# A change to a kernel

A Trainium2 kernel in Tile. Each change is traced through the code before it is run; then its result is given, and at the end why.

## The inputs

The reference program's inputs, by name, type and shape:

~~~text
L0_attn_hidden_states: float32 [4, 512, 1024]
L0_attn_Wq: float32 [1024, 1024]
L0_attn_Wk: float32 [1024, 1024]
L0_attn_Wv: float32 [1024, 1024]
L0_attn_Wo: float32 [1024, 1024]
L0_ffn_weight: float32 [1024, 1024]
L0_ffn_bias: float32 [1024]
L0_ffn_gate_w: float32 [8, 1024]
L0_ffn_in_channel_scale: float32 [8, 1024]
L0_ffn_out_channel_scale: float32 [8, 1024]
~~~

## The kernel

This version passes the check below. Parts that the changes do not touch are left out, as marked.

~~~python
from contextlib import ExitStack
import numpy as np
import concourse.bass as bass
import concourse.tile as tile
from concourse import mybir
from concourse.masks import make_identity
from concourse._compat import with_exitstack
F32 = mybir.dt.float32
F32R = mybir.dt.float32r
AF = mybir.ActivationFunctionType
ALU = mybir.AluOpType
AX = mybir.AxisListType
PE = mybir.EngineType.PE
DVE = mybir.EngineType.DVE
ACT = mybir.EngineType.Activation
PSUM = bass.MemoryType.PSUM
DRAM = bass.MemoryType.DRAM
B, S, E = 4, 512, 1024
H, D = 16, 64
NE = 8
P = 128
NT = B * S
NC = E // P
NPAIR = H // 2
NGRP = NPAIR // 2
TPB = S // P
HALF = 512
TH = S // 2
MASK_VAL = -1000000000.0
EPS = 1e-05
SCALE = 0.125
T_BANKS = [
    [(0, 0, i) for i in range(4)],
    [(1, 0, i) for i in range(4)],
    [(0, 1, 1), (0, 1, 2), (0, 1, 3), (0, 3, 3)],
    [(1, 1, 1), (1, 1, 2), (1, 1, 3), (1, 3, 3)],
    [(0, 2, 2), (0, 2, 3), (1, 2, 2), (1, 2, 3)],
]
def t_place(h, j):
    return [(h, 0), (2 + h, 0), (4, 256 * h), (2 + h, 384)][j]
@with_exitstack
# ... lines 42 to 56 left out
):
    nc = tc.nc
    ctx.enter_context(tc.manual_schedule(engines={PE}))
    cp = ctx.enter_context(tc.tile_pool(name="const", bufs=1))
    st = ctx.enter_context(tc.tile_pool(name="stats", bufs=4))
    sgp = ctx.enter_context(tc.tile_pool(name="sign", bufs=1))
    dp = ctx.enter_context(tc.tile_pool(name="spill", bufs=1, space=DRAM))
    ident = cp.tile([P, P], F32, name="ident")
    make_identity(nc, ident)
    mask = cp.tile([P, P], F32, name="mask")
    nc.gpsimd.memset(mask, 0.0)
    nc.gpsimd.affine_select(
        out=mask,
        in_=mask,
        compare_op=ALU.is_ge,
        fill=MASK_VAL,
# ... lines 73 to 76 left out
    eps = cp.tile([P, 1], F32, name="eps")
    nc.gpsimd.memset(eps, EPS)
    warm = cp.tile([P, 1], F32, name="warm")
    nc.scalar.activation(warm, eps, AF.Sqrt)
    gw = cp.tile([P, NC, 32], F32, name="gw")
    nc.gpsimd.memset(gw, 0.0)
    isc = cp.tile([P, E], F32R, name="isc")
    osc = cp.tile([P, E], F32R, name="osc")
    high = cp.tile([P, 8], F32, name="high")
# ... lines 86 to 96 left out
    row_kind = cp.tile([P, 3], F32, name="row_kind")
    xn_d = dp.tile([B, TPB, P, E], F32, name="xn_d")
    at_d = dp.tile([B, TPB, P, E], F32, name="at_d")
    rt_d = dp.tile([B, TPB, 32, P], F32, name="rt_d")
    sg = {n: sgp.tile([P, E], F32R, name=f"sg{n}") for n in range(NC - 1)}
    actx, pctx = ExitStack(), ExitStack()
    xp = ctx.enter_context(tc.tile_pool(name="xn", bufs=2))
    xip = ctx.enter_context(tc.tile_pool(name="xin", bufs=2))
    rtp = ctx.enter_context(tc.tile_pool(name="rt", bufs=2))
    ring = ctx.enter_context(tc.tile_pool(name="ring", bufs=4, space=PSUM))
    def right(*a, **k):
        return actx.enter_context(tc.tile_pool(*a, side="right", **k))
    def left(*a, **k):
        return pctx.enter_context(tc.tile_pool(*a, **k))
    qk = right(name="qkv", bufs=4)
    pp = right(name="probs", bufs=2)
    ptp = right(name="probsT", bufs=1)
    ps_sc = right(name="ps_sc", bufs=2, space=PSUM)
    fp = left(name="forms", bufs=1)
    wp = left(name="w", bufs=3)
    tmp = left(name="tmp", bufs=2)
    tabs = left(name="tables", bufs=1)
    cos_sb = tabs.tile([P, S], F32, name="cos_sb")
    sin_sb = tabs.tile([P, S], F32, name="sin_sb")
    def bank(name):
        return ring.tile([P, S], F32, tag="r", name=name)
    def tp_bank(name):
        return bank(name).rearrange("p (t q) -> p t q", t=TPB)
    X, xin = {}, {}
    X1 = xp.tile([P, TPB, E], F32, tag="X", name="x_0")
    def load_x(b, t):
        if b == 0:
            xt = X1[:, t, :]
        else:
            xt = xip.tile([P, E], F32, tag="x", name=f"x_{b}_{t}")
        nc.sync.dma_start(out=xt, in_=x[(b * TPB + t) * P : (b * TPB + t + 1) * P, :])
        xin[b, t] = xt
    BN, MV = {}, {}
    def half_statistics(b, t, j):
        if j == 0:
            BN[b, t] = st.tile([P, 2, 6], F32, tag="bn", name=f"bn_{b}_{t}")
        tc.keep_in_program_order(
            nc.vector.bn_stats(BN[b, t][:, j, :], xin[b, t][:, j * HALF : (j + 1) * HALF])
        )
    def deviation(b, t):
        stats = BN[b, t]
        mv = st.tile([P, 2], F32, tag="mv", name=f"mv_{b}_{t}")
        nc.vector.bn_aggr(mv, stats)
        std = st.tile([P, 1], F32, tag="std", name=f"std_{b}_{t}")
        nc.scalar.activation(std, mv[:, 1:2], AF.Sqrt, bias=eps)
        MV[b, t] = mv, std
    def normalize(b, t):
        xt = xin[b, t]
        mv, std = MV[b, t]
        rstd = st.tile([P, 1], F32, tag="rstd", name=f"rstd_{b}_{t}")
        nc.vector.reciprocal(rstd, std)
        nc.vector.tensor_scalar(xt, xt, mv[:, 0:1], rstd, op0=ALU.subtract, op1=ALU.mult)
    def layernorm(b, t):
        half_statistics(b, t, 0)
        half_statistics(b, t, 1)
        deviation(b, t)
        normalize(b, t)
    def transpose_x(b, t, g):
        if b not in X:
            X[b] = xp.tile([P, NC, S], F32, tag="X", name=f"X_{b}")
        tp = tp_bank(f"xtp_{b}_{t}_{g}")
        for j in range(4):
            c = 4 * g + j
            nc.tensor.transpose(tp[:, j, :], xin[b, t][:, c * P : (c + 1) * P], ident)
        dst = X[b][:, 4 * g : 4 * g + 4, t * P : (t + 1) * P]
        if (g == 0 and b > 0) or (g == 1 and (b, t) == (0, TPB - 1)):
            nc.vector.tensor_copy(dst, tp)
        else:
            nc.scalar.copy(dst, tp)
        if g == 1:
            nc.sync.dma_start(
                out=xn_d[b, t].rearrange("p (c q) -> p c q", c=NC),
                in_=X[b][:, :, t * P : (t + 1) * P],
            )
    W, Q, K, V = {}, {}, {}, {}
# ... lines 177 to 182 left out
    def load_half_w(key, i):
        if i == 0:
            W[key] = wp.tile([P, 2, NC, P], F32, tag="w", name="w_%d_%d_%d" % key)
        nc.sync.dma_start(
            out=W[key][:, i].rearrange("p c n -> p (c n)"),
            in_=wqk[key[1], key[2]][:, i * E : (i + 1) * E],
        )
    waiting = [(key, i) for key in keys for i in range(2) if key[2] == 2 or i == 0]
    def load_w():
# ... lines 192 to 195 left out
        if m < 2:
            W[key] = wp.tile([P, 2, NC, P], F32, tag="w", name=f"w_{b}_{g}_{m}")
            nc.sync.dma_start(out=W[key].rearrange("p i c n -> p (i c n)"), in_=wqk[g, m])
        else:
            W[key, i] = wp.tile([P, NC, 2 * P], F32, tag="w", name=f"w_{b}_{g}_{m}_{i}")
# ... lines 201 to 203 left out
    SF, TF = {}, {}
    def quarters_w(key):
        if key[2] < 2:
            w = W[key]
            return w[:, 0, :4, :], w[:, 0, 4:, :], w[:, 1, :4, :], w[:, 1, 4:, :]
        w, v = W[key, 0], W[key, 1]
        return w[:, :4, :], w[:, 4:, :], v[:, :4, :], v[:, 4:, :]
    def quarters_x(b):
        t = X[b]
        return t[:, :4, :TH], t[:, :4, TH:], t[:, 4:, :TH], t[:, 4:, TH:]
    def form_w(key, n):
# ... lines 215 to 220 left out
        else:
            cols = 2 * P if n == 3 else P
            f = fp.tile([P, 4 * cols], F32, tag=f"S{n}", name="S%d_%d_%d_%d" % (n, *key))
# ... lines 224 to 232 left out
    def form_x(b, n):
        b11, b12, b21, b22 = quarters_x(b)
        if n > 1:
            f = fp.tile([P, 4, TH], F32, tag=f"T{n}", name=f"T{n}_{b}")
        elif b < B - 1:
            f = sgp.tile([P, 4, TH], F32, tag="last", name=f"T1_{b}")
# ... lines 239 to 248 left out
    def rotary(u, m, c):
        sc = SCALE if m == 0 else 1.0
        rot = qk.tile([P, S], F32, tag=f"rot{m}", name="rot%d_%d_%d_%d" % (m, *u))
        sw = tmp.tile([P, S], F32, tag="sw", name="sw%d_%d_%d_%d" % (m, *u))
        for r in range(0, P, 64):
            nc.scalar.activation(sw[r : r + 32, :], c[r + 32 : r + 64, :], AF.Copy, scale=sc)
            nc.scalar.activation(sw[r + 32 : r + 64, :], c[r : r + 32, :], AF.Copy, scale=sc)
        nc.vector.scalar_tensor_tensor(rot, c, sc, cos_sb, op0=ALU.mult, op1=ALU.mult)
        nc.gpsimd.tensor_tensor(sw, sw, sin_sb, op=ALU.mult)
        nc.gpsimd.tensor_tensor(rot, rot, sw, op=ALU.add)
        (Q, K)[m][u] = rot
    def project_qk(key):
        b, g, m = key
        pos = keys.index(key)
        after = keys[pos + 1] if pos + 1 < len(keys) else None
        a11, a12, a21, a22 = quarters_w(key)
        b11, b12, b21, b22 = quarters_x(b)
        un = "%d_%d_%d" % key
        c = [tmp.tile([P, S], F32, tag="c", name=f"c_{un}_{i}") for i in range(2)]
        def product(ps, wq, xq):
            for k in range(4):
                nc.tensor.matmul(
                    ps, lhsT=wq[:, k, :], rhs=xq[:, k, :], start=(k == 0), stop=(k == 3)
                )
                yield
        def halves(n):
            ps = bank(f"pj_{un}_{n}")
            return ps, ps[:, :TH], ps[:, TH:]
        def part(n):
            return tmp.tile([P, TH], F32, tag=f"part{n}", name=f"part_{un}_{n}", bufs=1)
        def add(out, ps, x):
            nc.vector.tensor_tensor(out, ps, x, op=ALU.add)
        _, p, r = halves(1)
        yield from product(p, a11, b11)
        yield from product(r, a12, b21)
        p1 = tmp.tile([P, S], F32, tag="part1", name=f"part_{un}_1", bufs=1)[:, :TH]
        nc.scalar.copy(p1, p)
        add(c[0][:, :TH], r, p1)
        if turn:
            rotary(*turn.pop(0))
        _, p, r = halves(2)
# ... lines 290 to 301 left out
        if pos:
            ps, p, r = halves(3)
            yield from product(r, SF[key, 1], TF[b, 1])
        else:
            ps, p, r = bank3
        if after:
# ... lines 308 to 311 left out
        p5 = tmp.tile([P, S], F32, tag="part1", name=f"part_{un}_5", bufs=1)[:, :TH]
        nc.scalar.copy(p5, r)
        nc.gpsimd.tensor_tensor(u2, u2, p5, op=ALU.add)
        nc.vector.tensor_tensor(
            c[1].rearrange("p (h n) -> p h n", h=2),
            ps.rearrange("p (h n) -> p h n", h=2),
            u3[:, None, :].to_broadcast((P, 2, TH)),
            op=ALU.add,
        )
        load_w()
        _, p, _ = halves(4)
        yield from product(p, SF[key, 4], b22)
        add(c[0][:, TH:], p, u2)
        if after and after[2] < 2:
            form_w(after, 4)
# ... lines 327 to 329 left out
    def project_v(key):
        b, g, _ = key
        pos = keys.index(key)
        after = keys[pos + 1] if pos + 1 < len(keys) else None
        a11, a12, a21, a22 = quarters_w(key)
        b11, b12, b21, b22 = quarters_x(b)
        un = "%d_%d_%d" % key
        for n in range(2):
            for i in range(2):
                V[b, g + n, i] = qk.tile(
                    [P, TPB, P], F32, tag="v", name=f"v_{b}_{g + n}_{i}", bufs=6
                )
        def product(n, wq, xq):
            ps = bank(f"pj_{un}_{n}").rearrange("p (t c) -> p t c", t=2)
            for j in range(2):
                for k in range(4):
# ... lines 346 to 354 left out
        PS = {}
        def quarter(n, i, h):
            return V[b, g + n, i][:, 2 * h : 2 * h + 2, :]
        def by_group(ps, n):
            return ps[:, :, n * P : (n + 1) * P]
        def part(n):
            p = tmp.tile([P, S], F32, tag="part1", name=f"part_{un}_{n}", bufs=1)
            p = p.rearrange("p (t c) -> p t c", t=2)
            nc.scalar.copy(p, PS[n])
            return p
        def add(out, ps, x):
            for n in range(2):
                nc.vector.tensor_tensor(
                    quarter(n, *out), by_group(PS[ps], n), x(n), op=ALU.add
                )
# ... lines 370 to 402 left out
        if after:
            form_w(after, 4)
    def projections(b):
        for key in keys:
            if key[0] == b:
                yield from (project_v if key[2] == 2 else project_qk)(key)
    turn = []
    PR, PT = {}, {}
    def probs(u, i):
        if i % 2:
            return PR[u, i]
        return PR[u, 0][:, :, P * i // 2 : P * i // 2 + (i + 1) * P]
    def scores(blocks):
        for u, i, ps in blocks:
            for h in range(2):
                r = h * D
                nc.tensor.matmul(
                    ps[:, h, :],
                    lhsT=Q[u][r : r + D, i * P : (i + 1) * P],
                    rhs=K[u][r : r + D, : (i + 1) * P],
                    start=True,
                    stop=True,
                )
        for u, i, ps in blocks:
            un = "%d_%d_%d" % u
            pt = probs(u, i)
            diag = ps[:, :, i * P : (i + 1) * P]
            nc.vector.tensor_tensor(
                diag, diag, mask[:, None, :].to_broadcast((P, 2, P)), op=ALU.add
            )
            nmx = st.tile([P, 2], F32, tag="nmx", name=f"nmx_{un}_{i}")
            nc.vector.tensor_reduce(nmx, ps, AX.X, ALU.max, negate=True)
            ssum = st.tile([P, 2], F32, tag="ssum", name=f"ssum_{un}_{i}")
            for h in range(2):
                nc.scalar.activation(
                    pt[:, h, :],
                    ps[:, h, :],
                    AF.Exp,
                    bias=nmx[:, h : h + 1],
                    accum_out=ssum[:, h : h + 1],
                )
            rs = st.tile([P, 2], F32, tag="rs", name=f"rs_{un}_{i}")
            nc.vector.reciprocal(rs, ssum)
            for h in range(2):
                nc.gpsimd.tensor_scalar(
                    pt[:, h, :], pt[:, h, :], rs[:, h : h + 1], 1.0,
                    op0=ALU.mult, op1=ALU.mult,
                )
    def sc_bank(u, n):
        return ps_sc.tile([P, 2, S], F32, tag="sc", name="sc_%d_%d_%d_%d" % (*u, n))
    def new_probs(u, n, cols, bufs):
        PR[u, n] = pp.tile(
            [P, 2, cols], F32, tag=f"p{n}", name="p%d_%d_%d_%d" % (n, *u), bufs=bufs
        )
    def scores_1(units):
        ps = sc_bank(units[0], 1)
        for u in units:
            new_probs(u, 1, 2 * P, 3)
        scores([(u, 1, ps[:, :, n * TH : (n + 1) * TH]) for n, u in enumerate(units)])
    def scores_3(units):
        for u in units:
            new_probs(u, 3, S, 2)
        scores([(u, 3, sc_bank(u, 3)) for u in units])
    def scores_02(units):
        blocks = []
        for u in units:
            new_probs(u, 0, S, 2)
            ps = sc_bank(u, 0)
            blocks += [(u, 2, ps[:, :, P:]), (u, 0, ps[:, :, :P])]
        scores(blocks)
    def transpose_p(u, n):
        un = "%d_%d_%d" % u
        if u not in PT:
            PT[u] = ptp.tile([P, 5, S], F32, tag="pT", name=f"pT_{un}")
        tp = tp_bank(f"ptp_{un}_{n}")
        for k, (h, j, i) in enumerate(T_BANKS[n]):
            nc.tensor.transpose(tp[:, k, :], probs(u, i)[:, h, j * P : (j + 1) * P], ident)
        dst = PT[u][:, n, :]
        src = tp.rearrange("p j q -> p (j q)")
        if n % 2:
            nc.vector.tensor_copy(dst, src)
        else:
            nc.scalar.copy(dst, src)
    def values(u):
        b, g, i = u
        pr = g + NGRP * i
        pv = bank("pv_%d_%d_%d" % u)
        for j in range(TPB):
            for h in range(2):
                r = h * D
                n, o = t_place(h, j)
                nc.tensor.matmul(
                    pv[r : r + D, j * P :],
                    lhsT=V[u][:, j, r : r + D],
                    rhs=PT[u][:, n, o : o + (TPB - j) * P],
                    start=(j == 0),
                    stop=(j == TPB - 1),
                )
        at = V[u].rearrange("p t c -> p (t c)")
        nc.vector.tensor_copy(at, pv)
        nc.sync.dma_start(
            out=at_d[b].rearrange("t p (c q) -> p t c q", c=NC)[:, :, pr, :],
            in_=at.rearrange("p (t q) -> p t q", t=TPB),
        )
    R = {}
    def router(b, step):
        if step == 0:
            lg = bank(f"lg_{b}")[:, :P]
            for c in range(NC):
                for t in range(TPB):
                    nc.tensor.matmul(
                        lg[32 * t : 32 * t + 32, :],
                        lhsT=gw[:, c, :],
                        rhs=X[b][:, c, t * P : (t + 1) * P],
                        start=(c == 0),
                        stop=(c == NC - 1),
                    )
            R["lg"] = st.tile([P, P], F32, tag="r", name=f"lgs_{b}", bufs=1)
            nc.scalar.copy(R["lg"], lg)
        elif step == 1:
            lt = bank(f"lt_{b}")[:, :P]
            nc.tensor.transpose(lt, R["lg"], ident)
            ltg = lt.rearrange("p (t e) -> p t e", e=32)[:, :, :NE]
            nmx = st.tile([P, TPB], F32, tag="rmx", name=f"rmx_{b}")
            nc.vector.tensor_reduce(nmx, ltg, AX.X, ALU.max)
            ex = st.tile([P, TPB, 32], F32, tag="r", name=f"rex_{b}", bufs=1)
            exv = ex[:, :, :NE]
            nc.vector.tensor_tensor(
                exv, ltg, nmx[:, :, None].to_broadcast((P, TPB, NE)), op=ALU.subtract
            )
            nc.scalar.activation(exv, exv, AF.Exp)
            ssum = st.tile([P, TPB], F32, tag="rsum", name=f"rsum_{b}")
            nc.vector.tensor_reduce(ssum, exv, AX.X, ALU.add)
            rs = st.tile([P, TPB], F32, tag="rrs", name=f"rrs_{b}")
            nc.vector.reciprocal(rs, ssum)
            nc.vector.tensor_tensor(
                exv, exv, rs[:, :, None].to_broadcast((P, TPB, NE)), op=ALU.mult
            )
            hi = st.tile([P, TPB, NE], F32R, tag="rhi", name=f"rhi_{b}", bufs=1)
            nc.vector.tensor_copy(hi, exv)
            hi = hi.bitcast(F32)
            for n in (3, 2):
                nc.vector.tensor_tensor(
                    ex[:, :, n * NE : (n + 1) * NE], exv, hi, op=ALU.subtract
                )
            for n in (1, 0):
                nc.vector.tensor_copy(ex[:, :, n * NE : (n + 1) * NE], hi)
            R["ex"] = ex
        else:
            rt = bank(f"rt_{b}")[:, :P]
            nc.tensor.transpose(rt, R["ex"].rearrange("p t e -> p (t e)"), ident)
            rT = st.tile([P, P], F32, tag="rT", name=f"rT_{b}", bufs=1)
            nc.vector.tensor_copy(rT, rt)
            for t in range(TPB):
                nc.sync.dma_start(out=rt_d[b, t], in_=rT[32 * t : 32 * t + 32, :])
    staged, scales, scales_done = {}, [], []
    def load_sign(n):
        staged[n] = xip.tile([P, E], F32, tag="x", name=f"wb_{n}")
        nc.sync.dma_start(out=staged[n], in_=wb[n // 4, n % 4])
    def load_scales(src):
        v = xip.tile([P, E], F32, tag="x", name="scales")
        nc.sync.dma_start(out=v, in_=src)
        scales.append(v)
    def split_scales(dst):
        v = scales.pop(0)
        h, low, sign = (row_kind[:, n : n + 1] for n in range(3))
        pin = tc.keep_in_program_order
        if not scales_done:
            pin(nc.vector.tensor_reduce(h, high, AX.X, ALU.max))
            pin(nc.vector.tensor_scalar(low, h, -1.0, 1.0, op0=ALU.mult, op1=ALU.add))
            pin(nc.vector.tensor_scalar(sign, h, 2.0, -1.0, op0=ALU.mult, op1=ALU.add))
        scales_done.append(dst)
        pin(nc.vector.tensor_copy(dst, v))
        pin(nc.vector.tensor_scalar(v, v, low, None, op0=ALU.mult))
        pin(
            nc.vector.scalar_tensor_tensor(
                dst, dst.bitcast(F32), sign, v, op0=ALU.mult, op1=ALU.add
            )
        )
    def make_sign(n):
        if n == NC - 1:
            sg[n] = sgp.tile([P, E], F32R, tag="last", name=f"sg{n}")
        for j in range(2):
            cols = slice(j * HALF, (j + 1) * HALF)
            wj, sj = staged[n][:, cols], sg[n][:, cols]
            tc.keep_in_program_order(nc.vector.tensor_scalar(sj, wj, 0.0, None, op0=ALU.is_lt))
            nc.vector.scalar_tensor_tensor(
                sj, wj, 0.0, sj.bitcast(F32), op0=ALU.is_gt, op1=ALU.subtract
            )
    pairs = [(b, t) for b in range(B) for t in range(TPB // 2)]
    XP, RT, HI, LO, Z = {}, {}, {}, {}, {}
    def load_xn(q):
        b, t = pairs[q]
        if q < 2:
            if q == 0:
                XP["first"] = xp.tile([P, 2, 2, NC, P], F32, tag="X", name="xp_01")
            XP[q] = XP["first"][:, q]
        else:
            XP[q] = xsp.tile([P, 2, NC, P], F32, tag="xp", name=f"xp_{q}")
        for i in range(2):
            nc.sync.dma_start(out=XP[q][:, i].rearrange("p c q -> p (c q)"), in_=xn_d[b, t + 2 * i])
        RT[q] = rtp.tile([P, 2, P], F32R, tag="rt", name=f"rt_{q}")
        for j in range(4):
# ... lines 606 to 609 left out
    def score_banks(name):
        both = [ps_sc.tile([P, 2, S], F32, tag="sc", name=f"{name}_{n}") for n in range(2)]
        return [both[n // 2][:, n % 2, :] for n in range(4)]
    def ring_banks(name):
        return [bank(f"{name}_{n}") for n in range(4)]
    def in_scales(q, banks=ring_banks):
        ps = [v.rearrange("p (r i q) -> p r i q", i=2, r=2) for v in banks(f"is_{q}")]
        for r in range(2):
            for j in range(4):
                rows, c = slice(32 * j, 32 * j + 32), 4 * r + j
                nc.tensor.matmul(
                    ps[j][:, r, :, :],
                    lhsT=isc[rows, c * P : (c + 1) * P],
                    rhs=RT[q][rows, :, :],
                    start=True,
                    stop=True,
                )
        by_j = XP[q].rearrange("p i (r j) q -> p i r j q", j=4)
# ... lines 628 to 630 left out
    def split(q, i):
        HI[q, i] = hl.tile([P, NC, P], F32R, tag="hi", name=f"hi_{q}_{i}")
        LO[q, i] = hl.tile([P, NC, P], F32R, tag="lo", name=f"lo_{q}_{i}")
        for c in range(0, NC, 4):
            xs, hi, lo = (v[:, c : c + 4, :] for v in (XP[q][:, i], HI[q, i], LO[q, i]))
            nc.scalar.copy(hi, xs)
            sub = nc.vector.tensor_tensor(lo, xs, hi.bitcast(F32), op=ALU.subtract)
            if q == 0:
                tc.keep_in_program_order(sub)
    z_place = {}
    def out_scales(q, banks=ring_banks):
        ps = banks(f"os_{q}")
        for n in range(4):
            i, k = n // 2, n % 2
            nc.tensor.matmul(
                ps[n],
                lhsT=RT[q][32 * n : 32 * n + 32, i, :],
                rhs=osc[32 * n : 32 * n + 32, k * HALF : (k + 1) * HALF],
                start=True,
                stop=True,
            )
        for n in range(4):
            i, k = n // 2, n % 2
            Z[q, i] = z_place[q % 2][i]
            nc.scalar.copy(Z[q, i][:, k * HALF : (k + 1) * HALF], ps[n])
    def keep_warm(n):
        idle = bank("idle")[:, :P]
        for _ in range(n):
            nc.tensor.transpose(idle, ident, ident)
# ... lines 660 to 666 left out
    waiting.pop(0)
    nc.sync.dma_start(out=gw[:, :, :NE], in_=gate_wT.rearrange("(c p) e -> p c e", p=P))
    load_w()
    load_w()
    nc.sync.dma_start(out=cos_sb, in_=cos)
    nc.sync.dma_start(out=sin_sb, in_=sin)
    fill = projections(0)
    with tc.manual_schedule(engines={DVE, ACT}):
        half_statistics(0, 0, 0)
        half_statistics(0, 0, 1)
        deviation(0, 0)
        for t in range(TPB):
            if t + 1 < TPB:
                half_statistics(0, t + 1, 0)
            else:
                form_w(keys[0], 3)
            normalize(0, t)
            transpose_x(0, t, 0)
            if t + 1 < TPB:
                half_statistics(0, t + 1, 1)
                deviation(0, t + 1)
# ... lines 688 to 694 left out
        form_w(keys[0], 1)
        form_x(0, 1)
        form_x(0, 2)
        form_w(keys[0], 2)
        form_x(0, 4)
        form_w(keys[0], 4)
    def attention_pieces(k, late):
        units = [(*groups[k], i) for i in range(2)]
        w, v = late
        def pt(u):
            return [lambda n=n: transpose_p(u, n) for n in range(5)] if u else []
        def with_values(scores_of, u):
            def both():
                scores_of(units)
                if u:
                    values(u)
            return both
        def wait():
            pass
        pieces = [
            *pt(w),
            with_values(scores_1, w),
            *pt(v),
            with_values(scores_3, v),
            wait,
            lambda: scores_02(units),
            wait,
            wait,
        ]
        return pieces, units
    def interleave(pieces, fill, n_fill):
        done = 0
        for n, piece in enumerate(pieces):
            piece()
            while done * len(pieces) < (n + 1) * n_fill:
                next(fill)
                done += 1
    late = None, None
    for k, (b, g) in enumerate(groups):
        pieces = []
        if k > 0:
            pieces, late = attention_pieces(k - 1, late)
        extra = []
        if g == 0:
            routing = [lambda n=n: router(b, n) for n in range(3)]
            if k == 0:
                nothing = lambda: None
                pieces = [
                    routing[0],
                    lambda: (load_scales(in_scale), load_scales(out_scale)),
                    routing[1],
                    nothing,
                    routing[2],
                    lambda: split_scales(isc),
                    nothing,
                    nothing,
                    nothing,
                ]
            else:
                if b < B - 1:
                    pieces.insert(7, routing[0])
                pieces.insert(10, routing[1])
                pieces.insert(13, routing[2])
        elif g == 1 and b + 1 < B:
            pieces.insert(12, lambda: [load_x(b + 1, t) for t in range(2)])
            if b == 0:
                pieces.insert(1, lambda: split_scales(osc))
        elif g > 1 and b + 1 < B:
            t0 = 2 * (g - 2)
            for t in range(t0, t0 + 2):
                layernorm(b + 1, t)
            extra = [
                lambda t=t, h=h: transpose_x(b + 1, t, h) for t in range(t0, t0 + 2) for h in range(2)
            ]
            if g == 2:
                extra.append(lambda: [load_x(b + 1, t) for t in (2, 3)])
        step = max(1, (len(pieces) + len(extra)) // (len(extra) + 1))
        for n, e in enumerate(extra):
            pieces.insert(min(len(pieces), (n + 1) * step + n), e)
        if len(pieces) > 18:
            pieces.append(lambda: None)
        if k in (5, 9, 12, 13):
            n = {5: 0, 9: 2, 12: 4, 13: 6}[k]
            pieces.insert(8, lambda: make_sign(n + 1))
            pieces.insert(4, lambda: make_sign(n))
            pieces.insert(0, lambda: (load_sign(n), load_sign(n + 1)))
        if b == B - 1:
            if g < 2:
                load_xn(g)
            if g in (1, 2):
                pieces.insert(3, lambda: in_scales(g - 1, score_banks))
            if g == 3:
                z_place[0] = [xip.tile([P, E], F32, tag="x", name=f"z0_{i}") for i in range(2)]
                pieces.insert(3, lambda: out_scales(0, score_banks))
        if k == 11:
            pieces.append(lambda: router(b + 1, 0))
        interleave(pieces, fill, 3 * 7 * 4 if k else 3 * 7 * 4 - 8)
        if g == NGRP - 1:
            for _ in fill:
                pass
            if b + 1 < B:
                for n in (3, 1, 2, 4):
# ... lines 797 to 799 left out
    def pool(side="left", **k):
        return ctx.enter_context(tc.tile_pool(side=side, reuse_waits="tile", **k))
# ... lines 802 to 805 left out
    bias_sb = vec.tile([P, E], F32, name="bias_sb")
    nc.sync.dma_start(out=bias_sb, in_=bias.to_broadcast((P, E)))
    quarter = {}
    for f, k in ((0, 1), (0, 0), (1, 1), (1, 0)):
        w = wop.tile([P, 4, HALF], F32, name=f"wo{f}{k}")
        for n in range(2):
            nc.sync.dma_start(
                out=w[:, 2 * n : 2 * n + 2, :].rearrange("p c n -> p (c n)"), in_=wo[k, 2 * f + n]
            )
# ... lines 815 to 820 left out
    rest = xp.tile([P, 2, 4, HALF], F32, tag="X", name="z1_t4")
    t4 = rest[:, 1]
    z_place[1] = [rest[:, 0, 2 * i : 2 * i + 2, :].rearrange("p c n -> p (c n)") for i in range(2)]
    def sum_wo(n, c):
        out_, x0, x1 = {
            1: (t1, b12, b11),
            2: (t2, b22, t1),
            3: (t3, b22, b12),
            4: (t4, b21, t2),
        }[n]
        tc.keep_in_program_order(
            nc.vector.tensor_tensor(out_[:, c, :], x0[:, c, :], x1[:, c, :], op=ALU.subtract)
        )
    def ffn(q, i, k):
        cols = slice(k * HALF, (k + 1) * HALF)
        acc = bank(f"ff_{q}_{i}_{k}")
        for c in range(NC):
            for part in (HI, LO):
                nc.tensor.matmul(
# ... lines 840 to 842 left out
                    start=(c == 0 and part is HI),
                    stop=(c == NC - 1 and part is LO),
                )
            if c % 2 and c < NC - 1:
                yield
        gate(q, i, k, acc)
        yield
    def gate(q, i, k, acc):
        cols = slice(k * HALF, (k + 1) * HALF)
        z = Z[q, i][:, cols]
        nc.vector.tensor_tensor(z, acc, z, op=ALU.mult)
        nc.gpsimd.tensor_tensor(z, z, bias_sb[:, cols], op=ALU.add)
        if q > 1:
            silu(q, i, k)
    def silu(q, i, k):
        z = Z[q, i][:, k * HALF : (k + 1) * HALF]
        g = work.tile([P, HALF], F32, tag="g", name=f"g_{q}_{i}_{k}")
        nc.scalar.activation(g, z, AF.Sigmoid)
        nc.gpsimd.tensor_tensor(z, z, g, op=ALU.mult)
    def gated(q):
        for i in range(2):
            for k in range(2):
                yield from ffn(q, i, k)
    def load_at(q):
        b, t = pairs[q]
        place = app if q == 1 else ap0
        AP_[q] = place.tile([P, 2, NC, P], F32, tag="ap", name=f"ap_{q}")
        for i in range(2):
            nc.sync.dma_start(out=AP_[q][:, i].rearrange("p c q -> p (c q)"), in_=at_d[b, t + 2 * i])
    AP_, SA, XR = {}, {}, {}
    load_at(0)
    u0, u1 = units = [(*groups[-1], i) for i in range(2)]
    w, v = late
    sums = iter([(n, c) for n in (1, 3) for c in range(4)])
    def dense(gates, n):
        for _ in range(n):
            next(gates)
            if n > 1:
                nxt = next(sums, None)
                if nxt:
                    sum_wo(*nxt)
    for n in range(5):
        transpose_p(w, n)
    split(0, 0)
    scores_1(units)
    split(0, 1)
    values(w)
    gates = gated(0)
    for ns in ((0, 1), (2, 3), (4,)):
        dense(gates, 2)
        for n in ns:
            transpose_p(v, n)
    scores_3(units)
    values(v)
    dense(gates, 6)
    split(1, 0)
    out_scales(1, score_banks)
    dense(gates, 4)
    for _ in gates:
        pass
    split(1, 1)
    scores_02(units)
    gates = gated(1)
    dense(gates, 10)
    for u in units:
        for ns in ((0, 1), (2, 3), (4,)):
            for n in ns:
                transpose_p(u, n)
            dense(gates, 1)
            if u == u1:
                sum_wo(2, ns[0] // 2)
        values(u)
    sum_wo(2, 3)
    for c in range(4):
        sum_wo(4, c)
    for _ in gates:
        pass
    actx.close()
    app = pool(side="right", name="ap", bufs=1)
    xsp = pool(side="right", name="xs", bufs=1)
    work = pool(side="right", name="work", bufs=2)
# ... lines 924 to 926 left out
    def form_a(q, n):
        a11, a12, a21, a22 = (AP_[q][:, i, 4 * f : 4 * f + 4, :] for i in range(2) for f in range(2))
        s = sp.tile([P, 4, P], F32, tag=f"S{n}", name=f"S{n}_{q}")
# ... lines 930 to 937 left out
        if q > 1:
            tc.keep_in_program_order(form)
    TS = {}
    def sign_sum(n):
        if n == 3:
            TS[n] = [sg[4], sg[5]]
        else:
            t = (app if n == 4 else tsp).tile(
                [P, 2, E], F32R, tag="ap" if n == 4 else f"T{n}", name=f"Tsg{n}"
            )
            TS[n] = [t[:, r, :] for r in range(2)]
# ... lines 949 to 958 left out
    PARTS = {}
    def parts(q, *operands):
        tiles = [
            hl.tile([P, NC, P], F32R, tag=tag, name=f"{tag}_{q}_{operands[0][0]}") for tag in ("hi", "lo")
        ]
        for j, (name, xs) in enumerate(operands):
            if name == "S2":
                s1, a11 = xs
                nc.vector.tensor_tensor(a11, s1, a11, op=ALU.subtract)
                xs = a11
            hi, lo = PARTS[q, name] = [v[:, 4 * j : 4 * j + 4, :] for v in tiles]
            nc.scalar.copy(hi, xs)
            nc.vector.tensor_tensor(lo, xs, hi.bitcast(F32), op=ALU.subtract)
    def quarters(q):
        return (XP[q][:, i, 4 * f : 4 * f + 4, :] for i in range(2) for f in range(2))
    def first_parts(q):
        a11, a12, a21, a22 = quarters(q)
        s3 = work.tile([P, HALF], F32, tag="g", name=f"S3_ff_{q}")
        s3 = s3.rearrange("p (c q) -> p c q", c=4)
        nc.vector.tensor_tensor(s3, a11, a21, op=ALU.subtract)
        nc.vector.tensor_tensor(a21, a21, a22, op=ALU.add)
        parts(q, ("a11", a11), ("S2", (a21, a11)))
        return lambda: parts(q, ("a12", a12), ("S3", s3))
    def gated_by_strassen(q):
        a11, a12, a21, a22 = quarters(q)
        signs11, signs21, signs22 = ([sg[n], sg[n + 1]] for n in (0, 2, 6))
        def product(lhs, rhs, name, ps=None):
            first = ps is None
            if first:
                ps = bank(f"ff_{q}_{name}")
            for c in range(4):
                for part in PARTS[q, lhs]:
# ... lines 991 to 999 left out
        def part(n):
            return sp.tile([P, HALF], F32, tag=f"part{n}", name=f"part_ff_{q}_{n}")
        def summed(i, k, ps, u):
            c = work.tile([P, HALF], F32, tag="c", name=f"cf_{q}_{i}_{k}")
            nc.vector.tensor_tensor(c, ps, u, op=ALU.add)
            gate(q, i, k, c)
        one = product("a11", signs11, 1)
        p1 = part(1)
        nc.scalar.copy(p1, one)
        ps = product("S2", TS[2], 6)
        u2 = part(2)
        nc.vector.tensor_tensor(u2, ps, p1, op=ALU.add)
        parts(q, ("S1", a21), ("a22", a22))
        gate(q, 0, 0, product("a12", signs21, 2, one))
        ps = product("S3", TS[3], 7)
        u3 = part(3)
        nc.vector.tensor_tensor(u3, ps, u2, op=ALU.add)
# ... lines 1017 to 1024 left out
    def project_out(q):
        b, t = pairs[q]
        rows = [slice((b * TPB + t + 2 * i) * P, (b * TPB + t + 2 * i + 1) * P) for i in range(2)]
        last = q == len(pairs) - 1
        xr_order = [(0, 0), (1, 0), (1, 1), (0, 1)] if last else [(0, 0), (1, 1), (1, 0), (0, 1)]
        def load_xr():
            i, k = xr_order.pop(0)
            XR[i, k] = work.tile([P, HALF], F32, tag="xr", name=f"xr_{q}_{i}_{k}")
            nc.sync.dma_start(out=XR[i, k], in_=x[rows[i], k * HALF : (k + 1) * HALF])
        load_xr()
        load_xr()
        a11, a12, a21, a22 = (AP_[q][:, i, 4 * f : 4 * f + 4, :] for i in range(2) for f in range(2))
        def product(n, lhs, rhs, ps=None):
            first = ps is None
            if first:
                ps = ps_wo.tile([P, HALF], F32, tag="wo", name=f"wo_{q}_{n}")
# ... lines 1041 to 1050 left out
        def part(n):
            return sp.tile([P, HALF], F32, tag=f"part{n}", name=f"part_{q}_{n}")
        def finish(i, k, ps, u=None):
            z = Z[q, i][:, k * HALF : (k + 1) * HALF]
            if u is not None:
                c = work.tile([P, HALF], F32, tag="c", name=f"c_{q}_{i}_{k}")
                nc.vector.tensor_tensor(c, ps, u, op=ALU.add)
                ps = c
            nc.vector.tensor_tensor(z, ps, z, op=ALU.mult)
            nc.gpsimd.tensor_tensor(z, z, XR[i, k], op=ALU.add)
            if xr_order:
                load_xr()
        def ahead_of(i, k, u):
            cols = slice(k * HALF, (k + 1) * HALF)
            c = work.tile([P, HALF], F32, tag="g", name=f"uz_{i}_{k}")
            nc.gpsimd.tensor_tensor(c, u, Z[q, i][:, cols], op=ALU.mult)
            nc.gpsimd.tensor_tensor(c, c, XR[i, k], op=ALU.add)
            return c
        def finish_last(i, cols, ps, c, queue):
            z = Z[q, i][:, cols]
            nc.vector.tensor_tensor(z, ps, z, op=ALU.mult)
            nc.vector.tensor_tensor(z, z, c, op=ALU.add)
            queue.dma_start(out=out[rows[i], cols], in_=z)
        yield
        one = product(1, a11, b11)
        p1 = part(1)
        nc.scalar.copy(p1, one)
        ps = product(6, SA[q, 2], t2)
        u2 = part(2)
        nc.vector.tensor_tensor(u2, ps, p1, op=ALU.add)
        yield
        finish(0, 0, product(2, a12, b21, one))
        ps = product(7, SA[q, 3], t3)
        u3 = part(3)
        nc.vector.tensor_tensor(u3, ps, u2, op=ALU.add)
# ... lines 1086 to 1097 left out
        ps = product(4, a22, t4)
# ... lines 1099 to 1107 left out
        for n in range(2):
            ps = ps_wo.tile([P, TH], F32, tag="wo", name=f"wo_{q}_3_{n}")
# ... lines 1110 to 1142 left out
        for _ in project_out(q):
# ... lines 1144 to 1153 left out
def _rotary_tables():
    f = np.float32
    inv = (f(1.0) / (f(10000.0) ** (np.arange(0, D, 2, dtype=f) / f(D)))).astype(f)
    ang = (np.arange(S, dtype=f)[None, :] * inv[:, None]).astype(f)
    return np.tile(np.cos(ang), (4, 1)).astype(f), np.tile(np.sin(ang), (4, 1)).astype(f)
def kernel(**inputs):
# ... lines 1160 to 1163 left out
    def by_group(w):
        w = w.reshape(E, H, D // 2, 2).transpose(0, 1, 3, 2).reshape(E, E)
        w = w.reshape(NC, P, 2, NGRP, P).transpose(3, 1, 2, 0, 4)
        return w.reshape(NGRP, P, 2 * E)
    def by_two_groups(w):
        w = w.reshape(NC, P, 2, NGRP // 2, 2 * P).transpose(3, 2, 1, 0, 4)
        return np.ascontiguousarray(w.reshape(NGRP // 2, 2, P, 2 * E))
    def by_half(w):
        return np.ascontiguousarray(
            w.reshape(4, 2, P, 2, HALF).transpose(3, 0, 2, 1, 4).reshape(2, 4, P, E)
        )
    cos, sin = _rotary_tables()
    arrays = {
# ... lines 1177 to 1183 left out
        "in_scale": np.tile(a["in_channel_scale"], (P // NE, 1)),
        "out_scale": np.tile(a["out_channel_scale"], (P // NE, 1)),
# ... lines 1186 to 1189 left out
    args = [
        nc.dram_tensor(f"in_{n}", v.shape, mybir.dt.from_np(v.dtype), kind="ExternalInput").ap()
        for n, v in arrays.items()
    ]
    args.append(nc.dram_tensor("out_0", (NT, E), F32, kind="ExternalOutput").ap())
# ... lines 1195 to 1199 left out
~~~

## The check

Each version is built for the chip and then run in the instruction-level simulator with its race detector on. The run must end, and the outputs must be finite and agree with the reference within bounds. A version can fail by a data race, a semaphore race, a deadlock, NaN or inf, wrong values, a read of memory that it has not written, or a refusal by the build. The simulator fills memory that was never written with NaN and refuses most reads of bytes that still belong to an earlier tile. Tile gives a tile its slot at its first write; tiles of one tag take their slots in the order in which the code first writes them, while other ready work may be reordered; a deadlock over slots is found when the kernel is built. The race detector takes semaphore waits and drains, with what follows from them, as order. Queue order serves between TensorE's matmuls and transposes, except in the row-tile case below; on another engine it does not order a compute instruction's write after an earlier compute instruction's read, whatever the distance. It also counts as data races, when nothing orders them, two engines on one PSUM bank and 32-partition quadrant, reads included; two matmuls from different row tiles of one tiling mode into one bank and quadrant; and two Pool instructions in which different Q7 cores both read or both write the same 16 partitions, the cores being counted from each operand's start partition. A wait on an engine's compute instruction covers its earlier compute instructions. Most reads of SBUF or PSUM bytes last written under another tensor's name are refused, padding included.

## Change 1, to the kernel above

~~~diff
--- before.py
+++ after.py
@@ -29,6 +29,8 @@
 MASK_VAL = -1000000000.0
 EPS = 1e-05
 SCALE = 0.125
+QCOL = [0, P, 3 * P, 6 * P]
+OFF = [0, 128, 256, 224]
 T_BANKS = [
     [(0, 0, i) for i in range(4)],
     [(1, 0, i) for i in range(4)],
@@ -409,34 +411,48 @@
     turn = []
     PR, PT = {}, {}
     def probs(u, i):
-        if i % 2:
-            return PR[u, i]
-        return PR[u, 0][:, :, P * i // 2 : P * i // 2 + (i + 1) * P]
-    def scores(blocks):
-        for u, i, ps in blocks:
+        return PR[u][:, :, QCOL[i] : QCOL[i] + (i + 1) * P]
+    SC = {}
+    def scores(u):
+        un = "%d_%d_%d" % u
+        PR[u] = pp.tile([P, 2, 10 * P], F32, tag="p", name=f"p_{un}")
+        SC[u, 1] = [bank(f"sc_{un}_1_{h}")[:, :TH] for h in range(2)]
+        SC[u, 3], both = (
+            ps_sc.tile([P, 2, S], F32, tag="sc", name=f"sc_{un}_{n}") for n in (3, 0)
+        )
+        SC[u, 2], SC[u, 0] = both[:, :, P:], both[:, :, :P]
+        def head(i, h):
+            return SC[u, i][h] if i == 1 else SC[u, i][:, h, :]
+        for i in (1, 3, 2, 0):
             for h in range(2):
                 r = h * D
                 nc.tensor.matmul(
-                    ps[:, h, :],
+                    head(i, h),
                     lhsT=Q[u][r : r + D, i * P : (i + 1) * P],
                     rhs=K[u][r : r + D, : (i + 1) * P],
                     start=True,
                     stop=True,
                 )
-        for u, i, ps in blocks:
-            un = "%d_%d_%d" % u
-            pt = probs(u, i)
-            diag = ps[:, :, i * P : (i + 1) * P]
-            nc.vector.tensor_tensor(
-                diag, diag, mask[:, None, :].to_broadcast((P, 2, P)), op=ALU.add
-            )
+    def softmax(u, *tiles):
+        un = "%d_%d_%d" % u
+        for i in tiles:
+            pt, ps = probs(u, i), SC[u, i]
             nmx = st.tile([P, 2], F32, tag="nmx", name=f"nmx_{un}_{i}")
-            nc.vector.tensor_reduce(nmx, ps, AX.X, ALU.max, negate=True)
+            at_once = [(ps[h][:, None, :], slice(h, h + 1)) for h in range(2)]
+            if i != 1:
+                at_once = [(ps, slice(0, 2))]
+                ps = [ps[:, h, :] for h in range(2)]
+            for v, hs in at_once:
+                diag = v[:, :, i * P : (i + 1) * P]
+                nc.vector.tensor_tensor(
+                    diag, diag, mask[:, None, :].to_broadcast((P, hs.stop - hs.start, P)), op=ALU.add
+                )
+                nc.vector.tensor_reduce(nmx[:, hs], v, AX.X, ALU.max, negate=True)
             ssum = st.tile([P, 2], F32, tag="ssum", name=f"ssum_{un}_{i}")
             for h in range(2):
                 nc.scalar.activation(
                     pt[:, h, :],
-                    ps[:, h, :],
+                    ps[h],
                     AF.Exp,
                     bias=nmx[:, h : h + 1],
                     accum_out=ssum[:, h : h + 1],
@@ -448,32 +464,33 @@
                     pt[:, h, :], pt[:, h, :], rs[:, h : h + 1], 1.0,
                     op0=ALU.mult, op1=ALU.mult,
                 )
-    def sc_bank(u, n):
-        return ps_sc.tile([P, 2, S], F32, tag="sc", name="sc_%d_%d_%d_%d" % (*u, n))
-    def new_probs(u, n, cols, bufs):
-        PR[u, n] = pp.tile(
-            [P, 2, cols], F32, tag=f"p{n}", name="p%d_%d_%d_%d" % (n, *u), bufs=bufs
-        )
-    def scores_1(units):
-        ps = sc_bank(units[0], 1)
-        for u in units:
-            new_probs(u, 1, 2 * P, 3)
-        scores([(u, 1, ps[:, :, n * TH : (n + 1) * TH]) for n, u in enumerate(units)])
-    def scores_3(units):
-        for u in units:
-            new_probs(u, 3, S, 2)
-        scores([(u, 3, sc_bank(u, 3)) for u in units])
-    def scores_02(units):
-        blocks = []
-        for u in units:
-            new_probs(u, 0, S, 2)
-            ps = sc_bank(u, 0)
-            blocks += [(u, 2, ps[:, :, P:]), (u, 0, ps[:, :, :P])]
-        scores(blocks)
+    def by_quarter(t):
+        return t.rearrange("p (a n) -> p a n", a=4)
+    def transpose_blocks(u):
+        y = ptp.tile([P, 20 * P], F32, tag="pT", name="y_%d_%d_%d" % u)
+        out = by_quarter(y).rearrange("p b (h n) -> p h b n", h=2)
+        for j in range(TPB):
+            for i in range(j, TPB):
+                src = probs(u, i)[:, :, j * P : (j + 1) * P]
+                o = OFF[j] + 32 * (i - j)
+                tc.keep_in_program_order(
+                    nc.vector.transpose(
+                        out[:, :, :, o : o + 32], src.rearrange("p h (b c) -> p h b c", b=4)
+                    )
+                )
+        PT[u] = by_quarter(PR[u].rearrange("p h n -> p (h n)"))
+        for n in range(4):
+            for a in range(4):
+                b = (a + n) % 4
+                nc.sync.dma_start(
+                    out=PT[u][32 * b : 32 * b + 32, a, :],
+                    in_=by_quarter(y)[32 * a : 32 * a + 32, b, :],
+                )
     def transpose_p(u, n):
         un = "%d_%d_%d" % u
         if u not in PT:
-            PT[u] = ptp.tile([P, 5, S], F32, tag="pT", name=f"pT_{un}")
+            PT[u] = ptp.tile([P, 20 * P], F32, tag="pT", name=f"pT_{un}")
+            PT[u] = PT[u].rearrange("p (n q) -> p n q", q=S)
         tp = tp_bank(f"ptp_{un}_{n}")
         for k, (h, j, i) in enumerate(T_BANKS[n]):
             nc.tensor.transpose(tp[:, k, :], probs(u, i)[:, h, j * P : (j + 1) * P], ident)
@@ -483,26 +500,34 @@
             nc.vector.tensor_copy(dst, src)
         else:
             nc.scalar.copy(dst, src)
-    def values(u):
+    def values(u, blocks=True):
         b, g, i = u
         pr = g + NGRP * i
         pv = bank("pv_%d_%d_%d" % u)
+        by_block = by_quarter(pv)
         for j in range(TPB):
             for h in range(2):
                 r = h * D
-                n, o = t_place(h, j)
+                if blocks:
+                    o = 320 * h + OFF[j]
+                    dst = by_block[r : r + D, :, 32 * j :]
+                    rhs = PT[u][:, :, o : o + 32 * (TPB - j)]
+                else:
+                    n, o = t_place(h, j)
+                    dst, rhs = pv[r : r + D, j * P :], PT[u][:, n, o : o + (TPB - j) * P]
                 nc.tensor.matmul(
-                    pv[r : r + D, j * P :],
-                    lhsT=V[u][:, j, r : r + D],
-                    rhs=PT[u][:, n, o : o + (TPB - j) * P],
-                    start=(j == 0),
-                    stop=(j == TPB - 1),
-                )
-        at = V[u].rearrange("p t c -> p (t c)")
-        nc.vector.tensor_copy(at, pv)
+                    dst, lhsT=V[u][:, j, r : r + D], rhs=rhs, start=(j == 0), stop=(j == TPB - 1)
+                )
+        at = V[u]
+        if blocks:
+            nc.scalar.copy(
+                at.rearrange("p t (a q) -> p t a q", q=32),
+                pv.rearrange("p (a t q) -> p t a q", a=4, q=32),
+            )
+        else:
+            nc.vector.tensor_copy(at.rearrange("p t c -> p (t c)"), pv)
         nc.sync.dma_start(
-            out=at_d[b].rearrange("t p (c q) -> p t c q", c=NC)[:, :, pr, :],
-            in_=at.rearrange("p (t q) -> p t q", t=TPB),
+            out=at_d[b].rearrange("t p (c q) -> p t c q", c=NC)[:, :, pr, :], in_=at
         )
     R = {}
     def router(b, step):
@@ -701,26 +726,24 @@
     def attention_pieces(k, late):
         units = [(*groups[k], i) for i in range(2)]
         w, v = late
-        def pt(u):
-            return [lambda n=n: transpose_p(u, n) for n in range(5)] if u else []
-        def with_values(scores_of, u):
+        u0, u1 = units
+        def nothing():
+            pass
+        def values_and_scores(before, u):
             def both():
-                scores_of(units)
-                if u:
-                    values(u)
+                if before:
+                    values(before)
+                scores(u)
+                softmax(u, 1, 3)
             return both
-        def wait():
-            pass
-        pieces = [
-            *pt(w),
-            with_values(scores_1, w),
-            *pt(v),
-            with_values(scores_3, v),
-            wait,
-            lambda: scores_02(units),
-            wait,
-            wait,
-        ]
+        pieces = [nothing] * 16
+        if v:
+            pieces[2] = lambda: transpose_blocks(v)
+        pieces[5] = values_and_scores(w, u0)
+        pieces[7] = lambda: softmax(u0, 2, 0)
+        pieces[10] = lambda: transpose_blocks(u0)
+        pieces[11] = values_and_scores(v, u1)
+        pieces[13] = lambda: softmax(u1, 2, 0)
         return pieces, units
     def interleave(pieces, fill, n_fill):
         done = 0
@@ -752,9 +775,8 @@
                 ]
             else:
                 if b < B - 1:
-                    pieces.insert(7, routing[0])
-                pieces.insert(10, routing[1])
-                pieces.insert(13, routing[2])
+                    pieces[1] = routing[0]
+                pieces[3], pieces[8] = routing[1:]
         elif g == 1 and b + 1 < B:
             pieces.insert(12, lambda: [load_x(b + 1, t) for t in range(2)])
             if b == 0:
@@ -771,8 +793,6 @@
         step = max(1, (len(pieces) + len(extra)) // (len(extra) + 1))
         for n, e in enumerate(extra):
             pieces.insert(min(len(pieces), (n + 1) * step + n), e)
-        if len(pieces) > 18:
-            pieces.append(lambda: None)
         if k in (5, 9, 12, 13):
             n = {5: 0, 9: 2, 12: 4, 13: 6}[k]
             pieces.insert(8, lambda: make_sign(n + 1))
@@ -881,37 +901,38 @@
                 nxt = next(sums, None)
                 if nxt:
                     sum_wo(*nxt)
-    for n in range(5):
-        transpose_p(w, n)
     split(0, 0)
-    scores_1(units)
+    transpose_blocks(v)
+    values(w)
+    scores(u0)
+    softmax(u0, 1, 3)
     split(0, 1)
-    values(w)
     gates = gated(0)
-    for ns in ((0, 1), (2, 3), (4,)):
-        dense(gates, 2)
-        for n in ns:
-            transpose_p(v, n)
-    scores_3(units)
-    values(v)
+    dense(gates, 2)
+    softmax(u0, 2, 0)
     dense(gates, 6)
     split(1, 0)
     out_scales(1, score_banks)
-    dense(gates, 4)
+    dense(gates, 6)
+    values(v)
+    scores(u1)
+    softmax(u1, 1, 3)
+    transpose_blocks(u0)
     for _ in gates:
         pass
     split(1, 1)
-    scores_02(units)
     gates = gated(1)
+    dense(gates, 2)
+    softmax(u1, 2, 0)
     dense(gates, 10)
-    for u in units:
-        for ns in ((0, 1), (2, 3), (4,)):
-            for n in ns:
-                transpose_p(u, n)
-            dense(gates, 1)
-            if u == u1:
-                sum_wo(2, ns[0] // 2)
-        values(u)
+    for ns in ((0, 1), (2, 3), (4,)):
+        for n in ns:
+            transpose_p(u1, n)
+        dense(gates, 1)
+        sum_wo(2, ns[0] // 2)
+    values(u0)
+    dense(gates, 1)
+    values(u1, blocks=False)
     sum_wo(2, 3)
     for c in range(4):
         sum_wo(4, c)
~~~

### Trace

1. The hunks in order.
- Constants: `QCOL = [0, 128, 384, 768]`, `OFF = [0, 128, 256, 224]`.
- `probs`, `scores`, `softmax`: one tile `PR[u]` [128, 2, 1280], tag "p". Block 1 scores go to two `ring` banks, blocks 3 and 2/0 to two "sc" tiles.
- The activation reads `ps[h]`.
- `transpose_blocks`: DVE 32×32 transposes into `y` (tag "pT", bufs=1), then 16 SBUF DMAs into the bytes of `PR[u]`.
- `transpose_p`: the tile is [128, 2560], viewed as five rows of 512.
- `values`: new block layout, ACT evacuation.
- `attention_pieces`, routing positions and the tail are reordered.

2. SBUF per partition. Old probs: p1 2048×3, p3 4096×2, p0 4096×2 = 22528 bytes. New: 10240×2 = 20480. "pT" stays 10240. PSUM pools are unchanged, and SBUF shrinks.

3. Probs columns per head: i=0 [0,128), i=1 [128,384), i=2 [384,768), i=3 [768,1280). They are disjoint and cover all 1280.

4. `y` layout. Each quarter has 640 columns, split into two heads of 320. Offsets `o`: j=0 gives 0, 32, 64, 96; j=1 gives 128, 160, 192; j=2 gives 256, 288; j=3 gives 224. All ten 32-column slots are written once, so `y` is fully written before the DMAs. Input and output are both [128, 2, 4, 32] in SBUF. The Trainium skill (VectorE: DVE Perf Modes) states that this transpose works on 32×32 blocks.

5. Values after the DMAs. The transpose gives y[32a+r, b, h, o+c] = P[q=32a+c, key=32b+r]. The DMA moves it to PT[32b+r, a, h, o+c], so the partition is the key and a is the query sub-block. n and a cover all 16 (a, b) pairs. Tile tracks the write over `PR[u]` after the transposes read it, under the same tensor name.

6. `values`. For j=0, `rhs` is [128, 4, 128] and `dst` is `by_block[.., :, 0:]`. For j=3, o=224 (544 for h=1), width 32, and `dst` is columns 96.. of each quarter. Column 32·i in a quarter is query tile i, matching 32j+32(i−j). The j=0 matmul with `start` writes all 512 columns, and the heads use quadrants 0-1 and 2-3. The copy `"p (a t q) -> p t a q"` restores token order. The arithmetic holds.

7. Row tiles and banks in `scores`. h=0 reads partitions 0-63 and h=1 reads 64-127, so these are two row tiles. Does one tile put both into one bank? Block 1 uses separate ring banks, and "sc" tiles hold h in separate banks of 512 fp32. Blocks 2 and 0 share a bank per h, from the same row tile. Within one call there is no conflict.

8. Slot reuse across units. For "sc", a new tile maps h to the same bank as before, and it waits on the release by the ACT readers. The ring slots are reused after their readers, which themselves waited on the matmul. In `softmax(u, 2, 0)`, DVE on block 0 and ACT on block 2 share a bank within one tile, which Tile serializes by bank.

9. Tag "p" with 2 slots, steady state. On entry, w is already transposed (piece 10 of the previous group) and v is not. Piece 2 transposes v. Piece 5 runs `values(w)`, freeing w's slot, and then softmax writes PR[u0]. Piece 11 runs `values(v)` before PR[u1]. PE order puts `values` ahead of `scores` each time. On the first trip w and v are None, so u0 and u1 take the two slots. `y` is released by its DMAs, which need only the transposes. No cycle appears here.

10. Ring with 4 slots. Can interleaved projection banks deadlock with the score banks? The piece at 5 allocates pv plus two score banks while `fill` is suspended in a product holding one bank, `ps` of `halves`. That makes four, and pv and both score banks have their readers inside the piece. A newly allocated bank may take any freed slot, so three short-lived tiles can pass through the free slots. `bank3` and the bodies of `project_qk` and `project_v` are partly left out, so the number of held banks is not shown.

11. Tags rot0/rot1 (bufs=4) and "v" (bufs=6). In the old order, Q and K of both units were last read at `scores_02`, piece 13 of 16. Now u0 is finished at piece 5 and u1 at piece 11, which is earlier. The first read also moves: it was piece 5 for both units and is now 5 and 11, not earlier. `values(w)` is at piece 5 and `values(v)` at piece 11, the same positions as before. The delayed `rotary(*turn.pop(0))` meets the same first index.

12. Routing. `pieces[1]`, `pieces[3]` and `pieces[8]` were `nothing`, so no piece is lost. The router steps stay in order 0, 1, 2. For b=3, step 0 was appended at k=11. `load_xn(0)` at g=0 of b=3 is traced before `interleave` and loads RT for batch 0 only. Router step 0 reads `X[b]`, written in the previous batch.

13. `in_scales` and `out_scales` with `score_banks` take both "sc" slots at index 3. Is an "sc" tile still waiting for a later-traced reader there? `both` is read by `softmax(u, 2, 0)` at pieces 7 and 13, inside the same group. At index 3 nothing is held. At k=13 the sign inserts at 4, 8 and 0 leave index 3 ahead of the first scores piece.

14. Tail. `values(w)` precedes `scores(u0)`, so PR holds v and u0. `softmax(u0, 2, 0)` is traced before `out_scales(1, score_banks)`, which frees "sc". `values(v)` precedes `scores(u1)`. Gate steps per `gated`: four yields per ffn, 16 in all. First: 2+6+6 = 14, with the rest drained. Second: 2+10+3+1 = 16, which is exactly the count, so `next` does not raise. With `ffn` suspended holding one `acc`, pv plus two score banks makes four.

15. "pT" in the tail. `y` of u0 is released by its DMAs before `transpose_p(u1, 0)` writes the new tile. `u1` is not in `PT`, so it gets that tile, and `values(u1, blocks=False)` uses the old layout. `sum_wo(2, 0..2)` and `sum_wo(2, 3)` still all run, after the sums for 1 and 3, which are exhausted by then.

16. Operand legality. The matmul output is a strided PSUM pattern inside one bank, with partitions from dim 0. The DMAs take partitions from dim 0 with contiguous 2560-byte rows. The Trainium skill does not say whether the DVE transpose accepts fp32 with a four-dimensional pattern. A refusal there would come at build time.

17. Weighing. No certain fault was found. Ranked by when they would be met: a build refusal of the 4-D `nc.vector.transpose`, then a slot cycle through DVE order pins or the ring, then a bank race. The riskiest new access is the DMA overwrite of `PR[u]`. It is closed by writing through `PT[u] = by_quarter(PR[u]...)`, the same tracked tile. The forecast is a pass.

Verdict before the run: it passes the check (chance of passing: 66 in 100).

### Result

The version passed the check.

## Why change 1 passed

A near version failed with a data race:

~~~text
PsumBankConflict: PSUM bank conflict (core 0): PE WRITE(sc_0_0_0_1_667) and the earlier PE WRITE(sc_0_0_0_1_667) both use PSUM bank 2, partitions 0-31, and nothing orders them: the earlier instruction is PE instruction #235 and engine PE is only synchronized with PE instructions through #214. PSUM collision: two Tensor Engine matmuls from different row tiles (stationary operands at SBUF partitions 0 and 64, tiling mode 64x128) write the same PSUM bank quadrant (partitions 0-127 and 0-127) without ordering. The PE array runs different row tiles of one tiling mode concurrently; on trn2 this is NRT error 1004 (PSUM_COLLISION) at 4 or more fp32 columns per matmul and silently wrong sums at 1-2 c [cut]
~~~

From that version to this one:

~~~diff
--- before.py
+++ after.py
@@ -417,14 +417,16 @@
         un = "%d_%d_%d" % u
         PR[u] = pp.tile([P, 2, 10 * P], F32, tag="p", name=f"p_{un}")
-        SC[u, 1] = bank(f"sc_{un}_1").rearrange("p (h n) -> p h n", h=2)
+        SC[u, 1] = [bank(f"sc_{un}_1_{h}")[:, :TH] for h in range(2)]
         SC[u, 3], both = (
             ps_sc.tile([P, 2, S], F32, tag="sc", name=f"sc_{un}_{n}") for n in (3, 0)
         )
         SC[u, 2], SC[u, 0] = both[:, :, P:], both[:, :, :P]
+        def head(i, h):
+            return SC[u, i][h] if i == 1 else SC[u, i][:, h, :]
         for i in (1, 3, 2, 0):
             for h in range(2):
                 r = h * D
                 nc.tensor.matmul(
-                    SC[u, i][:, h, :],
+                    head(i, h),
                     lhsT=Q[u][r : r + D, i * P : (i + 1) * P],
                     rhs=K[u][r : r + D, : (i + 1) * P],
@@ -436,15 +438,20 @@
         for i in tiles:
             pt, ps = probs(u, i), SC[u, i]
-            diag = ps[:, :, i * P : (i + 1) * P]
-            nc.vector.tensor_tensor(
-                diag, diag, mask[:, None, :].to_broadcast((P, 2, P)), op=ALU.add
-            )
             nmx = st.tile([P, 2], F32, tag="nmx", name=f"nmx_{un}_{i}")
-            nc.vector.tensor_reduce(nmx, ps, AX.X, ALU.max, negate=True)
+            at_once = [(ps[h][:, None, :], slice(h, h + 1)) for h in range(2)]
+            if i != 1:
+                at_once = [(ps, slice(0, 2))]
+                ps = [ps[:, h, :] for h in range(2)]
+            for v, hs in at_once:
+                diag = v[:, :, i * P : (i + 1) * P]
+                nc.vector.tensor_tensor(
+                    diag, diag, mask[:, None, :].to_broadcast((P, hs.stop - hs.start, P)), op=ALU.add
+                )
+                nc.vector.tensor_reduce(nmx[:, hs], v, AX.X, ALU.max, negate=True)
             ssum = st.tile([P, 2], F32, tag="ssum", name=f"ssum_{un}_{i}")
             for h in range(2):
                 nc.scalar.activation(
                     pt[:, h, :],
-                    ps[:, h, :],
+                    ps[h],
                     AF.Exp,
                     bias=nmx[:, h : h + 1],
~~~

The most fragile place is the block-1 score matmuls in `scores`. With `r = h * D`, head 0 takes `lhsT` from partition 0 and head 1 from partition 64, so they are two row tiles. The rule comes from the Trainium skill (PSUM — Partial Sum Buffer): different row tiles must not write one bank at once, and software must keep them apart. The message states the same rule.

The near version had `bank(f"sc_{un}_1").rearrange("p (h n) -> p h n", h=2)`. That puts two heads of 256 fp32 columns into one bank of 512. The message names that tile, `sc_0_0_0_1_667`, twice, on bank 2, with stationary operands at partitions 0 and 64. PE instruction #235 is likely the h=0 matmul.

The passing version writes `[bank(f"sc_{un}_1_{h}")[:, :TH] for h in range(2)]`. These are two live tiles, so they occupy two banks.

The original kernel used `sc_bank`, shaped `[P, 2, S]`, where each h owns a full bank and the two units split its columns from the same row tile. Blocks 3, 2 and 0 keep that shape.

The remaining changed lines adapt `scores` and `softmax` to the list of banks. Chip behaviour was not run.

The trace in hindsight. Step 7 decided it: it identified the two row tiles and found that block 1 "uses separate ring banks".

Step 11 is false, for the first attention trip, in "was piece 5 for both units", in "piece 13 of 16" with "which is earlier", and in "meets the same first index". On the first attention trip, `pt(None)` gave an empty list, so the old `scores_1` stood at index 0 of 6 pieces, not at 5, and the old `scores_02` at index 3 of 6. The new `scores(u1)` stands at index 11 of 16, so on that trip the last read of u1 moved later in the group, not earlier. The pass verdict is unaffected.

Step 10 rested on left-out lines for the number of held ring banks. Step 16 left the 4-D fp32 `nc.vector.transpose` open. The result settles both for the build and simulator only. Step 17 named the `PR[u]` overwrite as riskiest, while the near version broke at the step 7 banks.

To carry over. When a change repacks per-head score outputs in PSUM and the heads' `lhsT` start at partitions 0 and 64, compute each output's bank. Two such heads, in one tiling mode and with outputs on the same 32-partition quadrants, still need separate banks or an explicit order between their matmuls, even if both fit into one 512-column bank.
